# A change to a kernel

A Trainium2 kernel in Tile for eight cores. Each change is traced through the code before it is run; then its result is given, and at the end why.

## The inputs

From the reference program:

~~~python
kernel_name = 'mk_seq_preln_d1_jaxref_r8_6cd500'
~~~

The reference program's inputs, by name, type and shape, before any split over the cores:

~~~text
L0_attn_x: bfloat16 [4, 512, 256]
L0_attn_Wq: bfloat16 [256, 256]
L0_attn_Wk: bfloat16 [256, 256]
L0_attn_Wv: bfloat16 [256, 256]
L0_attn_Wo: bfloat16 [256, 256]
L0_attn_lq1: bfloat16 [8]
L0_attn_lk1: bfloat16 [8]
L0_attn_lq2: bfloat16 [8]
L0_attn_lk2: bfloat16 [8]
L0_ffn_router_weight: bfloat16 [16, 256]
L0_ffn_e_bias: bfloat16 [16]
L0_ffn_w_up: bfloat16 [16, 256, 128]
L0_ffn_w_down: bfloat16 [16, 128, 256]
L0_ffn_shared_up: bfloat16 [256, 512]
L0_ffn_shared_down: bfloat16 [512, 256]
~~~

## The kernel

This version passes the check below.

~~~python
import math
import numpy as np
import concourse.bass as bass
import concourse.tile as tile
from concourse import mybir
from concourse.libnrt import PhysicalAddress, get_dma_mask_from_physical, logical_to_physical_core_id
BF = mybir.dt.bfloat16
F32 = mybir.dt.float32
I16 = mybir.dt.int16
ALU = mybir.AluOpType
AF = mybir.ActivationFunctionType
AX = mybir.AxisListType
LAMBDA_INIT = 0.8 - 0.6 * math.exp(-0.3 * 12)
EPS = 1e-5
N_WARM = 8
PE_, ACT_, DVE_ = mybir.EngineType.PE, mybir.EngineType.Activation, mybir.EngineType.DVE
def route(k, node, logical):
    first = logical - logical % 8
    phys = [logical_to_physical_core_id(first + r, node, trn_type="TRN2") for r in range(8)]
    masks = []
    for p in phys:
        free = get_dma_mask_from_physical(p, phys[0])
        masks.append(sum(1 << e for e in range(16) if free >> e & 1))
    rank = logical % 8
    assert phys[rank] == k % 128
    return rank, PhysicalAddress.from_phys(phys[0]), masks[rank], sum(m.bit_count() for m in masks)
def input_shard_spec():
    return {"L0_attn_x": (("core_a", "core_b"), None, None)}
def _mask_table():
    k = np.arange(128)[:, None]
    i = np.arange(64)[None, :]
    big = np.float32(3.3895e38)
    return np.stack([np.where(k <= 2 * i + h, big, np.float32(0)) for h in range(2)]).astype(np.float32)
def kernel(tc, ins, outs):
    nc = tc.nc
    out = outs[0]
    x = ins["L0_attn_x"]
    pid = nc.partition_id()
    h = pid % 2
    mask_dram = nc.inline_tensor(_mask_table(), name="mask_tab")
    hv = np.zeros((128, 8), np.float32)
    for p in range(128):
        hv[p, (p % 32) // 8] = 8 ** -0.5
        hv[p, 4 + p // 32] = 1.0
    hv_dram = nc.inline_tensor(hv, name="hv_tab")
    tie_dram = nc.inline_tensor((-np.arange(16, dtype=np.float32) * 2.0 ** -22)[None], name="tie_tab")
    from contextlib import ExitStack
    with ExitStack() as es:
        cst = es.enter_context(tc.sbuf_pool(name="cst", bufs=1))
        wk = es.enter_context(tc.sbuf_pool(name="wk", bufs=2))
        pp = es.enter_context(tc.sbuf_pool(name="pp", bufs=8))
        psc = es.enter_context(tc.psum_pool(name="psc", bufs=2))
        ppo = es.enter_context(tc.psum_pool(name="ppo", bufs=1))
        ppd = es.enter_context(tc.psum_pool(name="ppd", bufs=1))
        pms = es.enter_context(tc.psum_pool(name="pms", bufs=2))
        nc.scalar.preload_act_table_set("natural_log_exp_and_others")
        zt = cst.tile([128, 512], BF, name="zt")
        nc.vector.memset(zt[:], 0.0)
        pz_ = ppo.tile([128, 512], F32, name="po")
        for i in range(N_WARM):
            nc.tensor.matmul(pz_[:], lhsT=zt[:, 0:128], rhs=zt[:], start=True, stop=True)
        xt = cst.tile([128, 4, 256], BF, name="xt")
        xv = x[0].rearrange("(t p) d -> p t d", p=128)
        nc.sync.dma_start(out=xt[:, 0:2], in_=xv[:, 0:2])
        nc.scalar.dma_start(out=xt[:, 2:4], in_=xv[:, 2:4])
        def load_w(name, eng, rows, cols):
            t = cst.tile([128, rows // 128, cols], BF, name=name)
            eng.dma_start(out=t[:], in_=ins[name].rearrange("(k p) c -> p k c", p=128))
            return t
        wq = load_w("L0_attn_Wq", nc.sync, 256, 256)
        wkk = load_w("L0_attn_Wk", nc.scalar, 256, 256)
        hvt = cst.tile([128, 8], F32, name="hvt")
        nc.sync.dma_start(out=hvt[:], in_=hv_dram[:])
        wv = load_w("L0_attn_Wv", nc.sync, 256, 256)
        lv = cst.tile([128, 4, 8], BF, name="lv")
        for i, n in enumerate(("L0_attn_lq1", "L0_attn_lk1", "L0_attn_lq2", "L0_attn_lk2")):
            nc.sync.dma_start(out=lv[:, i], in_=ins[n][:].partition_broadcast(128))
        ident = cst.tile([128, 128], BF, name="ident")
        nc.gpsimd.memset(ident[:], 1.0)
        nc.gpsimd.affine_select(
            out=ident[:], in_=ident[:], pattern=[[-1, 128]], compare_op=ALU.is_equal,
            fill=0.0, base=0, channel_multiplier=1,
        )
        epst = cst.tile([128, 1], F32, name="epst")
        nc.vector.memset(epst[:], EPS)
        lnli = cst.tile([128, 1], F32, name="lnli")
        nc.vector.memset(lnli[:], math.log(1.0 - LAMBDA_INIT))
        mask = cst.tile([128, 64], BF, name="mask")
        nc.gpsimd.dma_start(out=mask[:], in_=mask_dram[bass.ds(h, 1)].rearrange("o k i -> (o k) i"))
        VA = cst.tile([128, 4, 16, 17], BF, name="VA")
        nc.gpsimd.memset(VA[:, :, :, 16:17], 1.0)
        PZ = []
        for i in range(2):
            pz = cst.tile([128, 16, 128], BF, name=f"PZ{i}")
            nc.gpsimd.memset(pz[:, :, 0:64], 0.0)
            PZ.append(pz)
        wup = cst.tile([128, 2, 20, 128], BF, name="wup")
        wupv = ins["L0_ffn_w_up"].rearrange("e (k p) i -> p k e i", p=128)
        wo = load_w("L0_attn_Wo", nc.sync, 256, 256)
        for k in range(2):
            nc.sync.dma_start(out=wup[:, k, 0:16], in_=wupv[:, k])
        rw = cst.tile([16, 256], BF, name="rw")
        nc.sync.dma_start(out=rw[:], in_=ins["L0_ffn_router_weight"][:, :])
        nc.sync.dma_start(
            out=wup[:, :, 16:20].rearrange("p k e i -> p k (e i)"),
            in_=ins["L0_ffn_shared_up"].rearrange("(k p) i -> p k i", p=128),
        )
        wdn = cst.tile([128, 20, 256], BF, name="wdn")
        nc.sync.dma_start(out=wdn[:, 0:16], in_=ins["L0_ffn_w_down"].rearrange("e i d -> i e d"))
        nc.sync.dma_start(
            out=wdn[:, 16:20], in_=ins["L0_ffn_shared_down"].rearrange("(e i) d -> i e d", i=128)
        )
        bias = cst.tile([128, 16], BF, name="bias")
        nc.sync.dma_start(out=bias[:], in_=ins["L0_ffn_e_bias"][:].partition_broadcast(128))
        tie = cst.tile([128, 16], F32, name="tie")
        nc.sync.dma_start(out=tie[:], in_=tie_dram[0].partition_broadcast(128))
        xq = cst.tile([128, 2, 256], BF, name="xq")
        xqv = x[0].rearrange("(u p hh) d -> u p hh d", u=2, hh=2)
        for u in range(2):
            nc.gpsimd.dma_start(out=xq[:, u], in_=xqv[u][:, bass.ds(h, 1)].rearrange("p o d -> p (o d)"))
        every = cst.tile([128, 2, 8, 256], BF, name="every")
        nc.sync.dma_start(
            out=every[:].rearrange("p u (a b) d -> p (u a) (b d)", b=2),
            in_=zt[:].unsqueeze(1).to_broadcast([128, 8, 512]),
        )
        xT = cst.tile([128, 2, 512], BF, name="xT")
        KT = cst.tile([128, 2, 512], BF, name="KT")
        KM = cst.tile([128, 2, 4, 512], BF, name="KM")
        nc.gpsimd.memset(KM[:, :, :, 256:512], 0.0)
        QM = cst.tile([128, 2, 4, 256], BF, name="QM")
        mv1 = cst.tile([128, 4, 2], F32, name="mv1")
        ln1 = cst.tile([128, 4], F32, name="ln1")
        rs1 = cst.tile([128, 4], F32, name="rs1")
        st1 = cst.tile([128, 4, 6], F32, name="st1")
        def p_stats(t):
            nc.vector.bn_stats(out=st1[:, t], in_=xt[:, t])
        def p_rstd(u):
            for t in (2 * u, 2 * u + 1):
                nc.vector.bn_aggr(out=mv1[:, t], in_=st1[:, t])
            s = slice(2 * u, 2 * u + 2)
            nc.scalar.activation(out=ln1[:, s], in_=mv1[:, s, 1], func=AF.Ln, bias=epst[:])
            nc.scalar.activation(out=rs1[:, s], in_=ln1[:, s], func=AF.Exp, scale=-0.5)
        def p_xhat(u):
            xh = wk.tile([128, 2, 256], BF, name="xh")
            for t in range(2):
                tt = 2 * u + t
                nc.vector.tensor_scalar(
                    out=xh[:, t], in0=xt[:, tt], scalar1=mv1[:, tt, 0:1], scalar2=rs1[:, tt : tt + 1],
                    op0=ALU.subtract, op1=ALU.mult,
                )
            return xh
        def p_T(xh, pt):
            for t in range(2):
                for k in range(2):
                    nc.tensor.transpose(
                        pt[:, k, 128 * t : 128 * t + 128], xh[:, t, 128 * k : 128 * k + 128], ident[:]
                    )
        xTd = xT[:].rearrange("p k (i hh) -> p k i hh", hh=2)
        def p_k(u, c, pk):
            for k in range(2):
                nc.tensor.matmul(
                    pk, lhsT=wkk[:, k, 128 * c : 128 * c + 128], rhs=xT[:, k, 256 * u : 256 * u + 256],
                    start=(k == 0), stop=(k == 1),
                )
        def p_q(u, c, pq):
            for k in range(2):
                nc.tensor.matmul(
                    pq, lhsT=wq[:, k, 128 * c : 128 * c + 128],
                    rhs=xTd[:, k, 128 * u : 128 * u + 128, bass.ds(h, 1)],
                    start=(k == 0), stop=(k == 1),
                )
        def p_q_masked(u, c, pq):
            nc.vector.tensor_tensor(
                out=QM[:, c, :, 128 * u : 128 * u + 128], in0=pq.unsqueeze(1).to_broadcast([128, 4, 128]),
                in1=hvt[:, 0:4].unsqueeze(2).to_broadcast([128, 4, 128]), op=ALU.mult,
            )
        def p_v(u, eng):
            pv = pms.tile([128, 2, 256], F32, name="ms")
            for t in range(2):
                for k in range(2):
                    nc.tensor.matmul(
                        pv[:, t], lhsT=xT[:, k, 256 * u + 128 * t : 256 * u + 128 * t + 128],
                        rhs=wv[:, k], start=(k == 0), stop=(k == 1),
                    )
            eng(out=VA[:, 2 * u : 2 * u + 2, :, 0:16], in_=pv[:].rearrange("p t (v e) -> p t v e", e=16))
        with tc.manual_schedule(engines={PE_, ACT_, DVE_}):
            p_stats(0)
            p_stats(1)
            p_rstd(0)
            p_stats(2)
            p_stats(3)
            xh0 = p_xhat(0)
            pt0 = pms.tile([128, 2, 256], BF, name="ms")
            p_T(xh0, pt0)
            p_rstd(1)
            nc.vector.tensor_copy(out=xT[:, :, 0:256], in_=pt0[:])
            pk0 = pms.tile([128, 256], F32, name="ms")
            pq0 = ppd.tile([128, 128], F32, name="pd")
            p_k(0, 0, pk0[:])
            p_q(0, 0, pq0[:])
            for r in range(4):
                nc.scalar.activation(
                    out=KM[:, 0, r, 0:256], in_=pk0[:], func=AF.Copy, scale=hvt[:, 4 + r : 5 + r],
                )
            p_q_masked(0, 0, pq0[:])
            xh1 = p_xhat(1)
            pk1 = pms.tile([128, 256], F32, name="ms")
            pq1 = ppo.tile([128, 128], F32, name="po")
            p_k(0, 1, pk1[:])
            p_q(0, 1, pq1[:])
            p_q_masked(0, 1, pq1[:])
            pt1 = ppd.tile([128, 2, 256], BF, name="pd")
            p_T(xh1, pt1)
            nc.vector.tensor_copy(out=KT[:, 1, 0:256], in_=pk1[:])
            nc.vector.tensor_copy(out=xT[:, :, 256:512], in_=pt1[:])
            p_v(0, nc.vector.tensor_copy)
            for r in range(4):
                nc.vector.tensor_scalar(
                    out=KM[:, 1, r, 0:256], in0=KT[:, 1, 0:256], scalar1=hvt[:, 4 + r : 5 + r], scalar2=None,
                    op0=ALU.mult,
                )
        def prep1():
            pq = ppd.tile([128, 2, 128], F32, name="pd")
            pk = pms.tile([128, 2, 256], F32, name="ms")
            for c in range(2):
                p_q(1, c, pq[:, c])
            for c in range(2):
                p_k(1, c, pk[:, c])
            nc.vector.tensor_copy(out=KT[:, :, 256:512], in_=pk[:])
            p_q_masked(1, 0, pq[:, 0])
            for r in range(4):
                rs_ = slice(32 * r, 32 * r + 32)
                nc.gpsimd.tensor_copy(out=KM[rs_, :, r, 256:512], in_=KT[rs_, :, 256:512])
            p_q_masked(1, 1, pq[:, 1])
            yield
            p_v(1, nc.vector.tensor_copy)
        nlam = cst.tile([128, 1], F32, name="nlam")
        wrT = cst.tile([128, 2, 16], BF, name="wrT")
        biast = cst.tile([128, 16], F32, name="biast")
        def lam_const():
            lp = cst.tile([128, 2, 8], F32, name="lp")
            lvv = lv[:].rearrange("p (a b) e -> p a b e", b=2)
            nc.gpsimd.tensor_tensor(out=lp[:], in0=lvv[:, :, 0], in1=lvv[:, :, 1], op=ALU.mult)
            ls = cst.tile([128, 2], F32, name="ls")
            nc.vector.tensor_reduce(out=ls[:], in_=lp[:], axis=AX.X, op=ALU.add)
            le = cst.tile([128, 2], F32, name="le")
            nc.scalar.activation(out=le[:], in_=ls[:], func=AF.Exp)
            nc.vector.scalar_tensor_tensor(
                out=nlam[:], in0=le[:, 1:2], scalar=-LAMBDA_INIT, in1=le[:, 0:1],
                op0=ALU.add, op1=ALU.subtract,
            )
        def router_consts():
            pr = pms.tile([128, 2, 16], BF, name="ms")
            for k in range(2):
                nc.tensor.transpose(pr[:, k], rw[:, 128 * k : 128 * k + 128], ident[0:16, 0:16])
            nc.vector.tensor_scalar(out=wrT[:], in0=pr[:], scalar1=-1.0, scalar2=None, op0=ALU.mult)
            nc.gpsimd.tensor_tensor(out=biast[:], in0=bias[:], in1=tie[:], op=ALU.add)
        rms_ss = cst.tile([128, 2, 16], F32, name="rms_ss")
        att = cst.tile([128, 2, 16, 16], F32, name="att")
        y = cst.tile([128, 2, 256], BF, name="y")
        def apply_mask(ap, n, pool):
            m = mask[:].unsqueeze(1).to_broadcast([128, n, 64])
            if not pool:
                nc.vector.tensor_tensor(out=ap, in0=ap, in1=m, op=ALU.min)
            else:
                i = ap.bitcast(I16)
                nc.gpsimd.tensor_tensor(out=i, in0=i, in1=m.bitcast(I16), op=ALU.min)
        class Half:
            def __init__(self, u, c, order, norms):
                self.u, self.c, self.po = u, c, None
                self.units = [Unit(self, kb, rp) for kb, rp in order]
                self.left = [sum(1 for t in self.units if t.rp in (None, rp)) for rp in range(2)]
                self.norms = norms
            def norm(self, rp):
                u, c, po = self.u, self.c, self.po
                hs = slice(8 * rp, 8 * rp + 8)
                rec = wk.tile([128, 8], F32, name="rec")
                nc.vector.reciprocal(out=rec[:], in_=po[:, hs, 16])
                on = wk.tile([128, 8, 16], F32, name="on")
                nc.vector.tensor_tensor(
                    out=on[:], in0=po[:, hs, 0:16],
                    in1=rec[:].unsqueeze(2).to_broadcast([128, 8, 16]), op=ALU.mult,
                )
                onv = on[:].rearrange("p (a s) e -> p a s e", s=2)
                vs = slice(8 * c + 4 * rp, 8 * c + 4 * rp + 4)
                av = att[:, u, vs]
                nc.vector.scalar_tensor_tensor(
                    out=av, in0=onv[:, :, 1], scalar=nlam[:, 0:1], in1=onv[:, :, 0],
                    op0=ALU.mult, op1=ALU.add,
                )
                sq = wk.tile([128, 4, 16], F32, name="sq")
                nc.vector.tensor_tensor(out=sq[:], in0=av, in1=av, op=ALU.mult)
                nc.vector.tensor_reduce(out=rms_ss[:, u, vs], in_=sq[:], axis=AX.X, op=ALU.add)
        class Unit:
            def __init__(self, half, kb, rp):
                self.half, self.kb, self.rp = half, kb, rp
                self.masked = kb >= 2 * half.u
                self.delay = 1
                if self.masked:
                    self.delay = 3 if half.u == 1 or rp is None else 2
            def scores(self):
                u, c, kb = self.half.u, self.half.c, self.kb
                ks = slice(128 * kb, 128 * kb + 128)
                if self.rp is None:
                    ps = psc.tile([128, 4, 4, 64], F32, name="sc")
                    for r in range(4):
                        nc.tensor.matmul(
                            ps[:, r], lhsT=KM[:, c, r, ks], rhs=QM[:, c, :, 128 * u + 64 : 128 * u + 128],
                            start=True, stop=True,
                        )
                    self.P = PZ[c]
                    P = self.P[:, :, 64:128]
                    nc.scalar.activation(out=P, in_=ps[:].rearrange("p r v q -> p (r v) q"), func=AF.Exp)
                    apply_mask(P, 16, True)
                else:
                    ps = psc.tile([128, 2, 512], F32, name="sc")
                    for rr in range(2):
                        nc.tensor.matmul(
                            ps[:, rr], lhsT=KM[:, c, 2 * self.rp + rr, ks],
                            rhs=QM[:, c, :, 128 * u : 128 * u + 128], start=True, stop=True,
                        )
                    self.P = pp.tile([128, 8, 128], BF, name="P")
                    nc.scalar.activation(
                        out=self.P[:].rearrange("p a q -> p (a q)"),
                        in_=ps[:].rearrange("p a n -> p (a n)"), func=AF.Exp,
                    )
                    if self.masked:
                        apply_mask(self.P[:, :, 0:64], 8, u == 1)
            def pv(self):
                H = self.half
                first = H.po is None
                if first:
                    H.po = ppo.tile([128, 16, 17], F32, name="po")
                rps = (0, 1) if self.rp is None else (self.rp,)
                for rp in rps:
                    for j in range(8):
                        hd = 8 * rp + j
                        nc.tensor.matmul(
                            H.po[:, hd], lhsT=self.P[:, hd if self.rp is None else j],
                            rhs=VA[:, self.kb, 8 * H.c + hd // 2],
                            start=first, stop=True, skip_group_check=True,
                        )
                        first = False
                    H.left[rp] -= 1
                for rp in range(2):
                    if H.left[rp] == 0 and rp not in H.norms:
                        H.norms.append(rp)
                        H.norm(rp)
        def att_scale(u):
            lnr = wk.tile([128, 16], F32, name="lnr")
            nc.scalar.activation(out=lnr[:], in_=rms_ss[:, u], func=AF.Ln, scale=1.0 / 16, bias=epst[:])
            rr_ = wk.tile([128, 16], F32, name="rr_")
            nc.scalar.activation(out=rr_[:], in_=lnr[:], func=AF.Exp, scale=-0.5, bias=lnli[:])
            an = wk.tile([128, 16, 16], BF, name="an")
            nc.vector.tensor_tensor(
                out=an[:], in0=att[:, u], in1=rr_[:].unsqueeze(2).to_broadcast([128, 16, 16]), op=ALU.mult
            )
            return an
        class St:
            pass
        def post_a(S, u):
            S.u = u
            S.tail = u == 1
            pool, tag = (psc, "sc") if S.tail else (pms, "ms")
            an = att_scale(u)
            anf = an[:].rearrange("p v e -> p (v e)")
            yield
            pa = pool.tile([128, 2, 128], BF, name=tag)
            for k in range(2):
                nc.tensor.transpose(pa[:, k], anf[:, 128 * k : 128 * k + 128], ident[:])
            aT = wk.tile([128, 2, 128], BF, name="aT")
            nc.vector.tensor_copy(out=aT[:], in_=pa[:])
            yield
            pw = pool.tile([128, 256], F32, name=tag)
            for k in range(2):
                nc.tensor.matmul(pw[:], lhsT=aT[:, k], rhs=wo[:, k], start=(k == 0), stop=(k == 1))
            x1 = S.x1 = wk.tile([128, 256], F32, name="x1")
            nc.vector.tensor_tensor(out=x1[:], in0=pw[:], in1=xq[:, u], op=ALU.add)
            st = wk.tile([128, 6], F32, name="st")
            mv = wk.tile([128, 2], F32, name="mv")
            nc.vector.bn_stats(out=st[:], in_=x1[:])
            nc.vector.bn_aggr(out=mv[:], in_=st[:])
            xh = wk.tile([128, 2, 256], BF, name="x2hl")
            nc.vector.tensor_scalar(out=xh[:, 0], in0=x1[:], scalar1=mv[:, 0:1], scalar2=None, op0=ALU.subtract)
            nc.vector.scalar_tensor_tensor(
                out=xh[:, 1], in0=x1[:], scalar=mv[:, 0:1], in1=xh[:, 0], op0=ALU.subtract, op1=ALU.subtract,
            )
            ln = wk.tile([128, 1], F32, name="ln")
            nc.scalar.activation(out=ln[:], in_=mv[:, 1:2], func=AF.Ln, bias=epst[:])
            rs = wk.tile([128, 1], F32, name="rs")
            nc.scalar.activation(out=rs[:], in_=ln[:], func=AF.Exp, scale=-0.5)
            rs2 = S.rs2 = wk.tile([128, 1], F32, name="rs2")
            nc.scalar.activation(out=rs2[:], in_=ln[:], func=AF.Exp, scale=-1.0)
            x2T = S.x2T = wk.tile([128, 2, 2, 128], BF, name="x2T")
            yield
            px = pool.tile([128, 2, 2, 128], BF, name=tag)
            for s in range(2):
                for k in range(2):
                    nc.tensor.transpose(px[:, s, k], xh[:, s, 128 * k : 128 * k + 128], ident[:])
                if S.tail and s == 0:
                    nc.scalar.copy(out=x2T[:, s], in_=px[:, s])
                else:
                    nc.vector.tensor_copy(out=x2T[:, s], in_=px[:, s])
            yield
            plg = pool.tile([128, 16], F32, name=tag)
            for i, (s, k) in enumerate(((0, 0), (0, 1), (1, 0), (1, 1))):
                nc.tensor.matmul(plg[:], lhsT=x2T[:, s, k], rhs=wrT[:, k], start=(i == 0), stop=(i == 3))
            ex = wk.tile([128, 16], F32, name="ex")
            nc.scalar.activation(out=ex[:], in_=plg[:], func=AF.Exp, scale=rs[:, 0:1])
            scr = wk.tile([128, 16], F32, name="scr")
            nc.vector.tensor_scalar(out=ex[:], in0=ex[:], scalar1=1.0, scalar2=None, op0=ALU.add)
            nc.vector.reciprocal(out=scr[:], in_=ex[:])
            s8 = wk.tile([128, 4, 2, 4], F32, name="s8")
            nc.vector.tensor_tensor(
                out=s8[:], in0=scr[:].rearrange("p (g o e) -> p g o e", g=4, o=1).to_broadcast([128, 4, 2, 4]),
                in1=biast[:].rearrange("p (g o e) -> p g o e", g=4, o=1).to_broadcast([128, 4, 2, 4]), op=ALU.add,
            )
            s8f = s8[:].rearrange("p g o e -> p g (o e)")
            prs = wk.tile([128, 4, 2, 4], F32, name="prs")
            for d in range(2):
                nc.vector.tensor_tensor(
                    out=prs[:, :, d], in0=s8f[:, :, 0:4], in1=s8f[:, :, 1 + d : 5 + d], op=ALU.add
                )
            gs = wk.tile([128, 8], F32, name="gs")
            nc.gpsimd.memset(gs[:, 4:8], -1e30)
            nc.vector.tensor_reduce(
                out=gs[:, 0:4], in_=prs[:].rearrange("p g d e -> p g (d e)"), axis=AX.X, op=ALU.max
            )
            g8 = wk.tile([128, 8], F32, name="g8")
            nc.vector.max(out=g8[:], in_=gs[:])
            gm = wk.tile([128, 4], F32, name="gm")
            nc.vector.tensor_scalar(out=gm[:], in0=gs[:, 0:4], scalar1=g8[:, 1:2], scalar2=None, op0=ALU.is_ge)
            ms_ = wk.tile([128, 4, 4], F32, name="ms_")
            nc.vector.tensor_tensor(
                out=ms_[:], in0=s8f[:, :, 0:4], in1=gm[:].unsqueeze(2).to_broadcast([128, 4, 4]), op=ALU.mult
            )
            msf = ms_[:].rearrange("p a b -> p (a b)")
            nc.vector.tensor_tensor(out=msf, in0=msf, in1=tie[:], op=ALU.add)
            m8 = wk.tile([128, 8], F32, name="m8")
            nc.vector.max(out=m8[:], in_=msf)
            cb = S.cb = wk.tile([128, 16], BF, name="cb")
            den = wk.tile([128, 1], F32, name="den")
            nc.vector.scalar_tensor_tensor(
                out=cb[:], in0=msf, scalar=m8[:, 1:2], in1=scr[:], op0=ALU.is_ge, op1=ALU.mult,
                accum_out=den[:],
            )
            w = S.w = wk.tile([128, 1], F32, name="w")
            nc.vector.tensor_scalar(out=den[:], in0=den[:], scalar1=1e-20, scalar2=None, op0=ALU.add)
            nc.vector.reciprocal(out=den[:], in_=den[:])
            nc.vector.tensor_tensor(out=w[:], in0=den[:], in1=rs2[:], op=ALU.mult)
            S.done = True
        def post_up(S):
            tail = S.tail
            pd = S.pd = ppd.tile([128, 2, 256], F32, name="pd")
            n_g = 8 if tail else 4
            S.acts = []
            for e0, n in [(16, 4)] + [(e0, n_g) for e0 in range(0, 16, n_g)]:
                yield
                ph = (psc if tail else pms).tile([128, n, 128], F32, name="sc" if tail else "ms")
                for e in range(n):
                    for k in range(2):
                        nc.tensor.matmul(
                            ph[:, e], lhsT=wup[:, k, e0 + e], rhs=S.x2T[:, 0, k],
                            start=(k == 0), stop=(k == 1),
                        )
                r = wk.tile([128, n, 128], BF, name="r", bufs=6)
                q = wk.tile([128, n, 128], BF, name="q", bufs=6)
                if tail:
                    nc.scalar.activation(out=r[:], in_=ph[:], func=AF.Relu)
                    if e0 == 16:
                        nc.vector.tensor_tensor(out=q[:], in0=r[:], in1=r[:], op=ALU.mult)
                    else:
                        nc.scalar.activation(out=q[:], in_=r[:], func=AF.Square)
                else:
                    nc.vector.tensor_scalar(out=r[:], in0=ph[:], scalar1=0.0, scalar2=None, op0=ALU.max)
                    nc.gpsimd.tensor_tensor(out=q[:], in0=r[:], in1=r[:], op=ALU.mult)
                if e0 == 16:
                    for e in range(4):
                        nc.tensor.matmul(
                            pd[:, 1], lhsT=q[:, e], rhs=wdn[:, 16 + e], start=(e == 0), stop=(e == 3),
                            skip_group_check=True,
                        )
                    x1s = S.x1s = wk.tile([128, 256], F32, name="x1s")
                    nc.vector.scalar_tensor_tensor(
                        out=x1s[:], in0=pd[:, 1], scalar=S.rs2[:, 0:1], in1=S.x1[:], op0=ALU.mult, op1=ALU.add,
                    )
                else:
                    S.acts += [(e1, q[:, e1 - e0 : e1 - e0 + 4]) for e1 in range(e0, e0 + n_g, 4)]
        def post_down(S):
            for e1, q in S.acts:
                pc = pms.tile([128, 4, 128], F32, name="ms")
                for e in range(4):
                    nc.tensor.matmul(
                        pc[:, e], lhsT=S.cb[:, e1 + e : e1 + e + 1].to_broadcast([128, 128]), rhs=ident[:],
                        start=True, stop=True,
                    )
                a = wk.tile([128, 4, 128], BF, name="a")
                if S.tail and e1 >= 4:
                    cbt = wk.tile([128, 4, 128], BF, name="cbt")
                    nc.scalar.copy(out=cbt[:], in_=pc[:])
                    nc.vector.tensor_tensor(out=a[:], in0=q, in1=cbt[:], op=ALU.mult)
                else:
                    nc.vector.tensor_tensor(out=a[:], in0=q, in1=pc[:], op=ALU.mult)
                for e in range(4):
                    nc.tensor.matmul(
                        S.pd[:, 0], lhsT=a[:, e], rhs=wdn[:, e1 + e], start=False,
                        stop=(e1 + e == 15), skip_group_check=True,
                    )
            nc.vector.scalar_tensor_tensor(
                out=y[:, S.u], in0=S.pd[:, 0], scalar=S.w[:, 0:1], in1=S.x1s[:], op0=ALU.mult, op1=ALU.add,
            )
        F = lambda kb: [(kb, 0), (kb, 1)]
        halves = [
            Half(0, 0, F(0) + [(1, None)], []),
            Half(0, 1, [(1, None)] + F(0), []),
            Half(1, 0, F(1) + [(3, None)] + F(2) + F(0), []),
            Half(1, 1, [(3, None)] + F(2) + F(1) + F(0), []),
        ]
        units = [t for H in halves for t in H.units]
        S0, S1 = St(), St()
        p1, a0, u0 = prep1(), post_a(S0, 0), post_up(S0)
        steps = {
            1: [p1], 3: [p1, lam_const], 8: [router_consts], 9: [a0], 10: [a0], 12: [a0], 13: [a0], 15: [a0, u0],
            16: [u0], 17: [u0], 18: [u0], 19: [u0],
        }
        with tc.manual_schedule(engines={PE_}):
            for i, t in enumerate(units):
                t.scores()
                for j in range(i):
                    if j + units[j].delay == i:
                        units[j].pv()
                for f in steps.get(i, []):
                    if callable(f):
                        f()
                    else:
                        next(f, None)
            n = len(units)
            for j, t in enumerate(units):
                if j + t.delay >= n:
                    t.pv()
        for f in (p1, a0, u0):
            for _ in f:
                pass
        for _ in post_a(S1, 1):
            pass
        post_down(S0)
        for _ in post_up(S1):
            pass
        post_down(S1)
        ov = out.rearrange("b (u p hh) d -> u p b (hh d)", u=2, hh=2)
        with tc.collective(replica_groups=[list(range(8))], shared_outs=[every[:]], sems=2) as cc:
            for u in range(2):
                for arm in tc.SwitchCoreId([mybir.EngineType.Pool], n=256):
                    rank, root, mask_, total = route(int(arm), arm.node_id_4, arm.logical)
                    cc.remote_dma(
                        every[:, u, rank], y[:, u], remote_sem=cc.sems[u], pid=root.pnc,
                        routing_id=root.rid, dma_engine_mask=mask_,
                    )
                    if rank == 0:
                        cc.wait_inc(cc.sems[u], total, acquire=[every[:, u]])
            for u in range(2):
                (nc.sync, nc.scalar)[u].dma_start(
                    out=ov[u], in_=every[:, u].rearrange("p (b hh) d -> p b (hh d)", hh=2)
                )
~~~

## The check

Each version is built for the chip and then run in the instruction-level simulator with its race detector on. The run must end, and the outputs must be finite and agree with the reference within bounds. A version can fail by a data race, a semaphore race, a deadlock, NaN or inf, wrong values, a read of memory that it has not written, or a refusal by the build. The simulator fills memory that was never written with NaN and refuses most reads of bytes that still belong to an earlier tile. Tile gives a tile its slot at its first write; tiles of one tag take their slots in the order in which the code first writes them, while other ready work may be reordered; a deadlock over slots is found when the kernel is built.

## Change 1, to the kernel above

~~~diff
--- before.py
+++ after.py
@@ -209,17 +209,18 @@
             p_k(0, 1, pk1[:])
             p_q(0, 1, pq1[:])
             p_q_masked(0, 1, pq1[:])
-            pt1 = ppd.tile([128, 2, 256], BF, name="pd")
-            p_T(xh1, pt1)
             nc.vector.tensor_copy(out=KT[:, 1, 0:256], in_=pk1[:])
-            nc.vector.tensor_copy(out=xT[:, :, 256:512], in_=pt1[:])
-            p_v(0, nc.vector.tensor_copy)
             for r in range(4):
                 nc.vector.tensor_scalar(
                     out=KM[:, 1, r, 0:256], in0=KT[:, 1, 0:256], scalar1=hvt[:, 4 + r : 5 + r], scalar2=None,
                     op0=ALU.mult,
                 )
         def prep1():
+            pt1 = ppd.tile([128, 2, 256], BF, name="pd")
+            p_T(xh1, pt1)
+            nc.vector.tensor_copy(out=xT[:, :, 256:512], in_=pt1[:])
+            p_v(0, nc.vector.tensor_copy)
+            yield
             pq = ppd.tile([128, 2, 128], F32, name="pd")
             pk = pms.tile([128, 2, 256], F32, name="ms")
             for c in range(2):
@@ -297,7 +298,7 @@
                 self.masked = kb >= 2 * half.u
                 self.delay = 1
                 if self.masked:
-                    self.delay = 3 if half.u == 1 or rp is None else 2
+                    self.delay = 5 if rp is None else 4 if half.u == 1 else 2
             def scores(self):
                 u, c, kb = self.half.u, self.half.c, self.kb
                 ks = slice(128 * kb, 128 * kb + 128)
@@ -520,8 +521,8 @@
         S0, S1 = St(), St()
         p1, a0, u0 = prep1(), post_a(S0, 0), post_up(S0)
         steps = {
-            1: [p1], 3: [p1, lam_const], 8: [router_consts], 9: [a0], 10: [a0], 12: [a0], 13: [a0], 15: [a0, u0],
-            16: [u0], 17: [u0], 18: [u0], 19: [u0],
+            0: [p1], 1: [p1], 3: [p1, lam_const], 9: [router_consts], 12: [a0], 13: [a0], 15: [a0],
+            17: [a0, u0], 18: [u0], 19: [u0],
         }
         with tc.manual_schedule(engines={PE_}):
             for i, t in enumerate(units):
~~~

### Trace

1. Hunks in order.
 - Manual block: removes `pt1` (tag "pd"), `p_T(xh1, pt1)`, the copy to `xT[:, :, 256:512]`, and `p_v(0, ...)` (tag "ms", writes `VA[:, 0:2]`).
 - `prep1`: the same four lines go first, with a `yield` after.
 - `Unit.delay`: masked is 5 if `rp is None`, else 4 if `u == 1`, else 2 (before: 3, 3, 2). It moves the `pv` calls, which touch `H.po` (pool `ppo`, tag "po", one slot).
 - `steps`: `p1` at 0, 1, 3; `router_consts` at 9; `a0` at 12, 13, 15, 17; `u0` at 17, 18, 19.

2. Do the moved `xT` and `VA` writes still precede their readers? The first `next(p1)` is at step 0, after `t.scores()` of unit 0. Unit 0 reads `KM[:, 0, r, 0:128]` and `QM[:, 0, :, 0:128]`, both filled in the manual block. The first reader of `VA` is pv(0) at step 0+2=2. The first readers of `xT[..., 256:512]` are `p_q(1, c, ...)` and `p_k(1, c, ...)`, in the segment of step 1. Every writer is coded ahead of its reader, under the same names. `xh1` sits in `wk` with 2 slots and only `xh0` and `xh1` use that name. This closes.

3. Tag "pd" has one slot: `pq0`, `pt1`, `pq`, then `S.pd` at step 17. `pq0` is last read by `p_q_masked(0, 0, ...)`, and `pt1` by the copy before the yield. Each ends before the next first write. No new operand appears: the transposes still write a BF PSUM tile from BF input.

4. Unit numbering, with masked meaning `kb >= 2 * half.u`. Half 0: 0=(0,0), 1=(0,1), 2=(1,None). Half 1: 3=(1,None), 4=(0,0), 5=(0,1). Half 2: 6,7=F(1), 8=(3,None), 9,10=F(2), 11,12=F(0). Half 3: 13=(3,None), 14,15=F(2), 16,17=F(1), 18,19=F(0).
 New delays: 0,1: 2; 2,3: 5; 4,5: 2; 6,7: 1; 8: 5; 9,10: 4; 11,12: 1; 13: 5; 14,15: 4; 16 to 19: 1.

5. `if j + units[j].delay == i` gives pv steps: 0@2, 1@3, 4@6, then at step 7 units 2, 5, 6 in ascending j, at step 8 units 3 and 7, 11@12, at step 13 units 8, 9, 12, 10@14, 16@17, and at step 18 units 13, 14, 17. With the old delays: 0@2, 1@3, 2@5, 3 and 4@6, 5 and 6@7. There every half finished before the next began.

6. Does half 1 now open its accumulator while half 0 still needs its own? At step 6, pv(4) finds `H.po is None` for half 1 and runs `H.po = ppo.tile([128, 16, 17], F32, name="po")`, then writes it. Pool `ppo` is `bufs=1`. Half 0's tile was first written by pv(0) at step 2. Its remaining users are pv(2) at step 7 and the `norm` calls after it: `left` for half 0 starts at [2, 2], pv(0) and pv(1) leave [1, 1], and only pv(2) reaches 0.

7. Can pv(2) go ahead of pv(4) anyway? The loop stands under `tc.manual_schedule(engines={PE_})`, so the tensor engine keeps the written order: pv(4) before pv(2). The Trainium skill's tensor engine page also has matmuls start and complete in program order. pv(4)'s first matmul needs the "po" slot; that slot is freed after half 0's last accessors, pv(2) and its norms; pv(2) is behind pv(4) on the same engine. That is a closed cycle, independent of timing.

8. Is there a second slot or another tag to escape through? `pz_`, `pq1` and every `H.po` share tag "po" of the one-slot `ppo`; the banks are psc 2×2, ppo 1, ppd 1, pms 2, which is all 8. The cycle stands. A second one follows: pv(6) at step 7 opens half 2's tile while half 1 still awaits pv(3) at step 8.

9. Remaining places. `PZ[0]`: read by pv(2)@7, rewritten by unit 8 at step 8. `PZ[1]`: pv(3)@8, rewritten at step 13. Both keep order. Half 3 opens at 17, after half 2 ends at 14. `att_scale(0)` at step 12 is coded after both u=0 halves' norms at 7 and 8. `u0` at step 17 only takes `S.pd` and stops at its yield; at 18 it reads `x2T`, coded by the fourth `a0` call at 17. `wrT` is made at 9, and `plg` is written after the loop. None of these adds a fault.

10. Forecast: the step 6 request for the single "po" slot waits on pv(2), which the fixed engine order puts behind it. This is certain on every schedule and comes before any data question; the build should report a slot deadlock.

Verdict before the run: it deadlocks (chance of passing: 3 in 100).

### Result

The version deadlocked.

~~~text
concourse.bass_interp.DeadlockException: Deadlock detected!
Tile po_354 (needed by I-355, InstMatmult from kernel.py::339) is waiting for a slot of tag 'po' (without tag= or offset=, a tile's tag is its name) of pool 'ppo' (bufs=1); all of that tag's slots are held by po_300.
If the tiles on a line above must be live at the same time, raise bufs= for their tag or give some of them another tag.
Core 0, ins I-356, InstMatmult from kernel.py::339 deadlocked waiting for instruction I-355, InstMatmult from kernel.py::339 to start in instruction I-356
Core 0, ins I-357, InstMatmult from kernel.py::339 deadlocked waiting for instruction I-356, InstMatmult from kernel.py::339 to start in instruction I-357
Core 0, ins I-359, InstMatmult from kernel.py::339 deadlocked waiting for instruction I-358, InstMatmult from kernels/tile_own_4
~~~

## Trying a fix

Steps 6 and 7 found it: po_354, needed by I-355, is half 1's tile, po_300 half 0's, in the one-slot 'ppo'. The cut message agrees. Delay 5 for units 2 and 3 sets off both cycles, step 8's included; only u=0's value needs lowering, to 4.

~~~diff
--- before.py
+++ after.py
@@ -299,5 +299,5 @@
                 self.delay = 1
                 if self.masked:
-                    self.delay = 5 if rp is None else 4 if half.u == 1 else 2
+                    self.delay = 5 if rp is None and half.u == 1 else 4 if rp is None or half.u == 1 else 2
             def scores(self):
                 u, c, kb = self.half.u, self.half.c, self.kb
~~~

Unit 2 now runs its pv at step 6 ahead of unit 4, and unit 3 at step 7 ahead of units 5 and 6, since j ascends. Halves 0, 1 and 2 therefore end before their successors open; half 3 opens at 17, after 14. At most four P tiles wait, against eight slots, and PZ order holds. The moved xT, VA and router work could hide a second fault, but its recounted order closes. Chance of passing: 92 in 100.

The patched version was refused by the build.

~~~text
(TensorTensor: I-299)Source Kernel "test_kernel:timed_kernel"File "kernel.py",line 268 [ERROR] [NCC_EBIR039] Integer operation min with dtype int16 not supported on Pool engine - This operation/dtype combination is not supported on Pool engine. Bitwise ops (and, or, xor, not) are only supported on DVE for 32-bit integers. abs_value_int is a unary op and not valid for TensorTensor.
~~~

### A second try, on top of the first

The run names no slot of 'ppo', so the first fault is likely gone, and a refusal that it likely hid now shows. I-299, a TensorTensor, is an integer min with dtype int16 on the Pool engine. The only such code is the `else` branch of `apply_mask`, which bitcasts the P slice and the mask to I16 and calls `nc.gpsimd.tensor_tensor` with `ALU.min`. Units 2, 3, 8 and 13 reach it through `True`, and units 9, 10, 14 and 15 through `u == 1`. No line of change 1 wrote it: the starting kernel has it too, and the message does not explain why that version passed. A repair must take the same minimum in a supported form. The vector branch already serves units 0 and 1 in bfloat16. Exp gives no negative values and the mask has none, so both minima agree; all calls take that branch.

~~~diff
--- before.py
+++ after.py
@@ -260,11 +260,7 @@
         att = cst.tile([128, 2, 16, 16], F32, name="att")
         y = cst.tile([128, 2, 256], BF, name="y")
-        def apply_mask(ap, n, pool):
+        def apply_mask(ap, n):
             m = mask[:].unsqueeze(1).to_broadcast([128, n, 64])
-            if not pool:
-                nc.vector.tensor_tensor(out=ap, in0=ap, in1=m, op=ALU.min)
-            else:
-                i = ap.bitcast(I16)
-                nc.gpsimd.tensor_tensor(out=i, in0=i, in1=m.bitcast(I16), op=ALU.min)
+            nc.vector.tensor_tensor(out=ap, in0=ap, in1=m, op=ALU.min)
         class Half:
             def __init__(self, u, c, order, norms):
@@ -313,5 +309,5 @@
                     P = self.P[:, :, 64:128]
                     nc.scalar.activation(out=P, in_=ps[:].rearrange("p r v q -> p (r v) q"), func=AF.Exp)
-                    apply_mask(P, 16, True)
+                    apply_mask(P, 16)
                 else:
                     ps = psc.tile([128, 2, 512], F32, name="sc")
@@ -327,5 +323,5 @@
                     )
                     if self.masked:
-                        apply_mask(self.P[:, :, 0:64], 8, u == 1)
+                        apply_mask(self.P[:, :, 0:64], 8)
             def pv(self):
                 H = self.half
~~~

No int16 operation is left on Pool, and the vector form of the mask is one that units 0 and 1 already build. Values stay equal, since an infinite exp also becomes the mask's large finite number. The tensor engine keeps its order and the vector engine is not held to one there, so no new slot cycle arises. The remaining risk is that the back end stopped at its first complaint, or that simulation finds a fault not yet reached. Chance of passing: 87 in 100.

The patched version passed the check.

The run confirms both patches together; the patched version was not run on a chip. The order patch cures the deadlock and gives up one step of delay for units 2 and 3. The vector form removes the operation that the refusal names and gives up the mask minima on Pool. The same bfloat16 minimum issued on Pool is untried here.

## Why change 1 failed

The deciding rule comes from the code and the message. `ppo` has `bufs=1`, so a half's `H.po` gets its slot only once the previous half's tile has had its last use, and `manual_schedule(engines={PE_})` keeps the written order of the matmuls.

Before the change, delay 3 put pv(2) at step 5, ahead of pv(4) at step 6. Delay 5 put it at step 7, behind the pv(4) that waits for its slot.

The refusal after the first patch is a separate matter: its message says that an integer min of dtype int16 is not supported on the Pool engine. The starting kernel holds the same lines and passed the check, so what is printed does not settle why the refusal shows only there, nor that the deadlock had hidden it.

On a chip. The build stops while the instructions are being ordered, so no program exists and nothing reaches a chip.

The trace in hindsight. The forecast was right. Steps 6 and 7 decided it, and both hold.

Step 9 is false in "`u0` at step 17 only takes `S.pd`": `tile()` takes no slot, and the first write to `pd` comes in the segment of step 18. Step 3's "then `S.pd` at step 17" has the same slip. Neither touches the verdict.

The second cycle named in step 8 is real in the code but was not reached. The patched version lacks it, since pv(3) and pv(6) both fall in step 7 and j ascends. The trace did not foresee the refusal of the int16 minimum, which stands in lines that the change left alone.

To carry over. When a change moves the uses or the first writes of tiles that share a tag, list the order of the instructions on each engine whose order is fixed. While all slots of the tag are held, the first write of a new tile must not stand ahead of an instruction on that engine that must run before a slot is freed.
